# A change to a kernel

A Trainium2 kernel in raw Bass. Each change is traced through the code before it is run; then its result is given, and at the end why.

## The inputs

From the reference program:

~~~python
kernel_name = 'mk_prb_d1_jaxref_r8_b80a78'
~~~

The reference program's inputs, by name, type and shape:

~~~text
L0_attn_x: float32 [2, 2048, 128]
L0_attn_W_spin: float32 [128, 128]
L0_attn_b_spin: float32 [128]
L0_attn_W_global: float32 [128, 128]
L0_attn_W_J: float32 [128, 128]
L0_attn_beta: float32 [1]
L0_ffn_Wg: float32 [16, 128]
L0_ffn_bg: float32 [16]
L0_ffn_Wgu: float32 [16, 128, 256]
L0_ffn_bgu: float32 [16, 256]
L0_ffn_Wd: float32 [16, 128, 128]
L0_ffn_bd: float32 [16, 128]
~~~

## The kernel

This version passes the check below. Parts that the changes do not touch are left out, as marked.

~~~python
from contextlib import ExitStack
import concourse.bass as bass
from concourse import mybir
F32 = mybir.dt.float32
F32R = mybir.dt.float32r
BF16 = mybir.dt.bfloat16
U32 = mybir.dt.uint32
I32 = mybir.dt.int32
ALU = mybir.AluOpType
ACT = mybir.ActivationFunctionType
AX = mybir.AxisListType
P = 128
# ... lines 13 to 15 left out
def build(nc, x, W_spin, b_spin, W_global, W_J, beta, Wg, bg, Wgu, bgu, Wd, bd, out):
    NB, N, D = x.shape
    NE, _, F2 = Wgu.shape
    F = F2 // 2
    assert D == P and F == P and N == 2048 and NB == 2 and NE == 16
    TB = N // P
    NT = NB * TB
    CB = TB // 4
    NCH = NT // 4
    NSB = NCH
    STEPS = NSB * TB
    NSLOT_TILES = 2 * NT + NE
    NG = NSLOT_TILES // 4
    WC = F2 + D
    AC = D + NE
    SCALE = 1.0 / float(D) ** 0.5
# ... lines 32 to 34 left out
    MOE_AT = 5 * TB
    x_v = x.rearrange("b (p t) d -> b p t d", p=P)
    out_v = out.rearrange("b (p t) d -> b p t d", p=P)
    slots_x = nc.dram_tensor("slots_x", [NSLOT_TILES * P, D], F32, kind="Internal").ap()
    slots_y = nc.dram_tensor("slots_y", [NSLOT_TILES * P, D], F32, kind="Internal").ap()
    slots_x_v = slots_x.rearrange("(s p) d -> p s d", p=P)
    slots_y_v = slots_y.rearrange("(s p) d -> p s d", p=P)
    with ExitStack() as ctx:
        def sb(name, shape, dt=F32):
            return ctx.enter_context(nc.sbuf_tensor(name, shape, dt))
        def over(*groups):
            for group in groups[:-1]:
                with ExitStack() as turn:
                    yield [turn.enter_context(nc.sbuf_tensor(*t)) for t in group]
            yield [sb(*t) for t in groups[-1]]
# ... lines 50 to 56 stand in the diff
        (late,), (rows1,) = over((("late", [P, 2 * TB * D], F32),), (("rows1", [P, 2, TB, D], F32R),))
        rows = [sb("rows0", [P, 2, TB, D], F32R), rows1]
        gq = sb("gq", [P, 3, 2, 512], F32R)
        sl = sb("sl", [P, NT, AC])
        field, logit = sl[:, :, 0:D], sl[:, :, D:AC]
        (w3_st,), (ph,) = over((("w3_st", [P, 4, P], F32),), (("ph", [P, RING, 512], F32R),))
        (wg_f,), (pl,) = over((("wg_f", [NE, P], F32),), (("pl", [P, RING, 512], F32R),))
# ... lines 64 to 70 stand in the diff
        ident = sb("ident", [P, P])
        onesr = sb("onesr", [P, P], F32R)
        tri = sb("tri", [P, P], BF16)
        onesb = sb("onesb", [P, P], BF16)
# ... lines 75 to 78 left out
        AEh, AEl = sb("AEh", [P, NB, D + 2], F32R), sb("AEl", [P, NB, D], F32R)
# ... lines 80 to 83 left out
        stats = sb("stats", [P, NT, 6])
        mv = sb("mv", [P, NT, 2])
        rstd = sb("rstd", [P, NT])
        shift = sb("shift", [P, NT])
        epsc = sb("epsc", [P, 1])
        xsum = sb("xsum", [P, NB, CB + 1])
        mx4 = sb("mx4", [P, 4, 4])
        rden = sb("rden", [P, 4])
        w_slot = sb("w_slot", [P, NG, 4])
        warm = sb("warm", [P, 1])
        iot = sb("iot", [P, NSLOT_TILES], I32)
        mk = sb("mk", [P, 8, NT])
        w12 = sb("w12", [P, 2, NT])
        posu = sb("posu", [P, 2, NT], U32)
# ... lines 98 to 104 stand in the diff
        bufs = [late[:, 512 * k:512 * k + 512] for k in range(8)]
        KEY, OH1, OH2, TOT, INC, RANK = (w.rearrange("p (t e) -> p t e", t=NT) for w in bufs[0:6])
        MASK = bufs[6].rearrange("p (e t) -> p e t", e=NE)
        count_of = bufs[5][0:1, 0:NSLOT_TILES]
        small = bufs[7][:, 0:5 * NE].rearrange("p (k e) -> p k e", e=NE)
        rev, j128 = bufs[7][:, 5 * NE:6 * NE], bufs[7][:, 6 * NE:6 * NE + NT]
        def slot_hl(k):
            return tuple(w[:, k].rearrange("p (a b) -> p a b", a=4) for w in (ph, pl))
        slotT = [slot_hl(0), slot_hl(1)]
# ... lines 114 to 117 left out
        MX = PS[:, 4:6]
        O = PS[:, 6:8]
        T = MX
        ld_x = [sem(f"ld_x{c}") for c in range(NCH)]
        ld_w, ld_g, ld_o = sem("ld_w"), sem("ld_g"), sem("ld_o")
        ld_b, ld_e, ld_e0 = sem("ld_b"), sem("ld_e"), sem("ld_e0")
        consts, route_consts, zeroed = sem("consts"), sem("route_consts"), sem("zeroed")
        dchain = sem("dchain")
        dev_in, dev_out, rstd_ready = sem("dev_in"), sem("dev_out"), sem("rstd_ready")
        xn_ready = [sem("xn_ready0"), sem("xn_ready1")]
        folded, turned_w, w_out = sem("folded"), sem("turned_w"), sem("w_out")
        w_cut, bend_fill, bend_out = sem("w_cut"), sem("bend_fill"), sem("bend_out")
        h_fill, h_out, h_cut = sem("h_fill"), sem("h_out"), sem("h_cut")
        row_h, row_l = [sem("row_h0"), sem("row_h1")], [sem("row_l0"), sem("row_l1")]
        s_fill, s_hi, s_lo = sem("s_fill"), sem("s_hi"), sem("s_lo")
        exp_done, pv_done = sem("exp_done"), sem("pv_done")
        mx_fill, mx_free = sem("mx_fill"), sem("mx_free")
        nmz_ready, cr_done = sem("nmz_ready"), sem("cr_done")
        e_fill, e_free = sem("e_fill"), sem("e_free")
        mean_ready, grow_ready = sem("mean_ready"), sem("grow_ready")
        o_hi, o_lo = sem("o_hi"), sem("o_lo")
        tanh_ready = sem("tanh_ready")
        wfold, w_row, w_hi, w_lo = sem("wfold"), sem("w_row"), sem("w_hi"), sem("w_lo")
        b_one, bd_hi, bd_lo, wbd_clear, wbd_in = sem("b_one"), sem("bd_hi"), sem("bd_lo"), sem("wbd_clear"), sem("wbd_in")
        dlt, exp_dlt = sem("dlt"), sem("exp_dlt")
        oh_ready, routed, eid_ready, route_done = sem("oh_ready"), sem("routed"), sem("eid_ready"), sem("route_done")
        scat = [sem("scat0"), sem("scat1")]
        weights_in, w_kept, ones_in = sem("weights_in"), sem("w_kept"), sem("ones_in")
        route_dve, route_pool = sem("route_dve"), sem("route_pool")
        xg_in = [sem("xg_in0"), sem("xg_in1")]
        y_out = [sem("y_out0"), sem("y_out1")]
        t_fill, t_hi, t_lo = sem("t_fill"), sem("t_hi"), sem("t_lo")
# ... lines 150 to 157 stand in the diff
        GLOBAL_AT = {11: 0, 13: 1}
        COUNT_AT = {17: 0, 19: 1}
        def field_at(i):
            k, r = divmod(i - 24, TB)
            return (k, r // 2) if k >= 0 and r in (0, 2) and k not in (4, 7) else None
        def query_at(i):
            return i // TB + 2 if i % TB == 12 and i // TB + 2 < NSB else None
        s_order = [("T", 0), ("T", 1), ("T", 2), ("G", 0), ("T", 3), ("G", 1)]
        e_order = [("S", 0, h) for h in range(8)]
        for i in range(STEPS):
            if i == MOE_AT:
                e_order += [("F", 4, 0), ("F", 4, 1)]
            s_order.append(("X", i))
            if i in TURN_AT:
                s_order.append(("T", TURN_AT[i]))
# ... lines 173 to 178 left out
            if i in COUNT_AT:
                e_order.append(("R", COUNT_AT[i]))
            if field_at(i):
                e_order.append(("F", *field_at(i)))
# ... lines 183 to 190 stand in the diff
            return range(-(-4 * j // 3), -(-4 * (j + 1) // 3)) if j < 12 else ()
        def rows_fill(g):
            return g if isinstance(g, int) and g < 2 else 2 * g - 2
        def gated_fill(g):
            return g + NG if isinstance(g, int) and g >= NG - 2 else 2 * g + 3
        def bc(ap, shape, at):
            return ap.unsqueeze(at).broadcast_to(shape)
        def tiles4(ap):
            return ap.rearrange("p (a b) -> p a b", a=4)
        block = ctx.enter_context(nc.Block())
        @block.sync
        def _(sp):
            with nc.allow_non_contiguous_dma(reason="small vectors"):
                def load_x(c):
                    b, t = c // CB, 4 * (c % CB)
                    sp.dma_start(xn[:, 4 * c:4 * c + 4], x_v[b][:, t:t + 4]).then_inc(ld_x[c], 16)
                load_x(0)
                sp.dma_start(w3_st[:, 0], W_spin).then_inc(ld_w, 16)
                sp.dma_start(spinT[:, 0:1], b_spin.unsqueeze(1)).then_inc(ld_w, 16)
                sp.dma_start(w3_st[:, 1], W_J).then_inc(ld_w, 16)
                load_x(1)
                sp.dma_start(w3_st[0:NE, 3], Wg).then_inc(ld_g, 16)
                sp.dma_start(wg_f[:, 0:1], bg.unsqueeze(1)).then_inc(ld_g, 16)
                sp.dma_start(w3_st[:, 2], W_global).then_inc(ld_g, 16)
                load_x(2)
                load_x(3)
                sp.dma_start(betac[:], beta.partition_broadcast(P)).then_inc(ld_o, 16)
                for c in range(CB, NCH):
                    load_x(c)
                sp.dma_start(b_st[:, 0:F2], bgu).then_inc(ld_b, 16)
                sp.dma_start(b_st[:, F2:WC], bd).then_inc(ld_b, 16)
                sp.dma_start(w_f[:, :, 0:F2], Wgu.rearrange("e k n -> k e n")).then_inc(ld_e, 16)
                sp.dma_start(wgu0, Wgu[:, 0].partition_broadcast(P)).then_inc(ld_e0, 16)
                sp.dma_start(w_f[:, :, F2:WC], Wd.rearrange("e k n -> k e n")).then_inc(ld_e, 16)
# ... lines 225 to 231 stand in the diff
                sp.wait_ge(bd_hi, 1)
                sp.wait_ge(bd_lo, 1)
# ... lines 234 to 249 stand in the diff
                def results_out(g, u):
                    sp.wait_ge(y_ready, g - 1)
                    sp.dma_start(slots_y_v[:, bass.ds(4 * g - 8, 4)], xy[:, 2 + u]).then_inc(y_out[u], 16)
                rows_in(0, 0)
                rows_in(1, 1)
                with sp.Fori(1, NG // 2 - 1) as j:
                    for u in range(2):
                        rows_in(2 * j + u, u)
# ... lines 258 to 270 stand in the diff
        def _(pool):
            g = nc.gpsimd
            g.memset(ident[:], 0.0).then_inc(consts, 1)
            g.memset(epsc[:], EPS).then_inc(consts, 1)
            g.memset(bend[:, 0:1], 0.0).then_inc(consts, 1)
            pool.wait_ge(consts, 3)
            g.affine_select(out=ident[:], in_=ident[:], compare_op=ALU.not_equal, fill=1.0, base=0,
                            pattern=[[-1, P]], channel_multiplier=1).then_inc(consts, 1)
            g.memset(tri[:], 1.0).then_inc(consts, 1)
            pool.wait_ge(consts, 5)
            g.affine_select(out=tri[:], in_=tri[:], compare_op=ALU.is_gt, fill=0.0, base=0,
                            pattern=[[1, P]], channel_multiplier=-1).then_inc(consts, 1)
# ... lines 283 to 289 stand in the diff
            g.memset(AEh[0:1, :, D:D + 1].bitcast(F32), 1.0).then_inc(consts, 1)
            g.memset(wbd[:].bitcast(F32), 0.0).then_inc(wbd_clear, 1)
            def rows_hi(c):
                g.tensor_copy(rows[c // CB][:, 0, 4 * (c % CB):4 * (c % CB) + 4], xn[:, 4 * c:4 * c + 4]).then_inc(row_h[c // CB], 1)
            def rows_lo(c):
                b, t = c // CB, 4 * (c % CB)
                g.tensor_tensor(rows[b][:, 1, t:t + 4], xn[:, 4 * c:4 * c + 4], rows[b][:, 0, t:t + 4].bitcast(F32),
                                ALU.subtract).then_inc(row_l[b], 1)
            for c in range(CB):
                pool.wait_ge(xn_ready[0], c + 1)
                rows_hi(c)
# ... lines 301 to 304 left out
            for k in range(4):
                q = slice(k * NE // 4, (k + 1) * NE // 4)
                g.tensor_tensor(w_f[:, q, 0:F2], w_f[:, q, 0:F2], wgu0[:, q], ALU.subtract).then_inc(wfold, 1)
            pool.wait_ge(wfold, 4)
            g.memset(MASK, 1.0).then_inc(route_consts, 1)
            g.tensor_scalar(rev, iot[:, 0:NE], -1.0, float(NE), ALU.mult, ALU.add).then_inc(route_consts, 1)
            g.tensor_scalar(j128, iot[:, 0:NT], float(P), None, ALU.mult).then_inc(route_consts, 1)
# ... lines 312 to 314 left out
            for k in range(4):
                q = slice(k * NE // 4, (k + 1) * NE // 4)
                g.tensor_copy(wh[:, q], w_f[:, q]).then_inc(w_hi, 1)
                pool.wait_ge(w_hi, k + 1)
                g.tensor_tensor(wl[:, q], w_f[:, q], wh[:, q].bitcast(F32), ALU.subtract).then_inc(w_lo, 1)
            full, flat = [P, NT, NE], [P, NE, NT]
            for c in range(2):
                pool.wait_ge(route_dve, c + 1)
                g.tensor_tensor(KEY, KEY, bc(rev, full, 1), ALU.mult).then_inc(route_pool, 1)
            pool.wait_ge(route_dve, 3)
            g.tensor_tensor(ohb.rearrange("p (t e) -> p t e", t=NT), OH1, OH2, ALU.add).then_inc(oh_ready, 1)
            INC_E, TOT_E = (w.rearrange("p (e t) -> p e t", e=NE) for w in (bufs[4], bufs[3]))
            pool.wait_ge(route_dve, 4)
            g.tensor_tensor(INC_E, INC_E, TOT_E, ALU.subtract).then_inc(route_pool, 1)
            pool.wait_ge(route_dve, 5)
            pool.wait_ge(route_pool, 3)
            g.tensor_tensor(INC_E, INC_E, bc(small[:, 4], flat, 2), ALU.add).then_inc(route_pool, 1)
# ... lines 332 to 334 left out
            pool.wait_ge(zeroed, 16)
            pool.wait_ge(s_hi, s_no["T", NCH - 1] + 1)
            for c in range(2):
                if c:
                    pool.wait_ge(route_done, 1)
                    for k in range(CB, NCH):
                        t = 4 * (k - CB)
                        pool.wait_ge(row_h[1], k - CB + 1)
                        g.tensor_tensor(rows[1][:, 1, t:t + 4, 1:D], xn[:, TB + t:TB + t + 4, 1:D],
                                        rows[1][:, 0, t:t + 4, 1:D].bitcast(F32), ALU.subtract)
                    g.memset(rows[1][:, 0, :, 0:1].bitcast(F32), 1.0)
                    g.memset(rows[1][:, 1, :, 0:1].bitcast(F32), 0.0).then_inc(row_l[1], 1)
                    pool.wait_ge(scat[0], 16 * NT)
# ... lines 348 to 350 left out
                for t in range(NT):
                    pool.indirect_dma_start(slots_x, bass.IndirectOffsetOnAxis(ap=posu[:, c, t:t + 1], axis=0),
                                            xn[:, t], None).then_inc(scat[c], 16)
            def weights_out(n):
                u = n % 2
                pool.wait_ge(xg_in[u], 16 * (n // 2 + 1))
                g.tensor_copy(w_slot[:, n], xy[:, u, :, 0]).then_inc(w_kept, 1)
                pool.wait_ge(w_kept, n + 1)
                g.memset(xy[:, u, :, 0], 1.0).then_inc(ones_in, 1)
            weights_out(0)
# ... lines 361 to 387 stand in the diff
            def three(o, ah, al, bh, bl, start=True, stop=True):
                mm(o, ah, bh, start=start, stop=False)
                mm(o, ah, bl, start=False, stop=False)
# ... lines 391 to 396 left out
            def e_bank(*use):
                n = e_no[use]
# ... lines 399 to 401 left out
            def mx_bank(k, q):
                n = mx_no(k, q)
                if n >= 2:
                    before, use = divmod(n - 2, 17)
                    if use == 16:
                        pe.wait_ge(cr_done, before + 1)
# ... lines 408 to 410 left out
            pe.wait_ge(consts, 4)
# ... lines 412 to 416 left out
            turn(O[:, 0, 2 * P:3 * P], w3_st[:, 2], ident[:]).then_inc(turned_w, 1)
            mm(O[:, 1, 0:P], w3_st[:, 1], spinT[:], start=True, stop=True).then_inc(bend_fill, 1)
            def turn_tokens(c):
                o = s_bank("T", c)
                pe.wait_ge(xn_ready[c // CB], c % CB + 1)
# ... lines 422 to 424 left out
            def queries(k):
                o = s_bank("G", k)
                b, c = k // CB, k % CB
                pe.wait_ge(s_lo, s_no["T", k] + 1)
# ... lines 429 to 452 left out
            def spins_and_logits(b, h):
                o = e_bank("S", b, h)
                pe.wait_ge(s_lo, s_no["T", CB * b + h // 2] + 1)
# ... lines 456 to 459 left out
                m.then_inc(e_fill, 1)
            pe.wait_ge(w_cut, 1)
            for c in range(CB):
                pe.wait_ge(s_hi, s_no["T", c] + 1)
                if c == 2:
                    queries(1)
                for a in range(4):
                    maxima(0, 4 * c + a, a, c)
                    if a % 2:
# ... lines 469 to 474 stand in the diff
                o = s_bank("X", i)
                if j == 0:
                    pe.wait_ge(cr_done, k + 1)
                    if b and k == CB:
                        pe.wait_ge(s_lo, s_no["T", NCH - 1] + 1)
                three(o, xT[b][:, 0, j * P:(j + 1) * P], xT[b][:, 1, j * P:(j + 1) * P],
                      gq[:, k % 3, 0], gq[:, k % 3, 1]).then_inc(s_fill, 1)
            def values(i):
                k, j = divmod(i, TB)
                b = k // CB
                if j == 0 and k >= 2:
                    pe.wait_ge(o_lo, k - 1)
                if j == 0 and k in (5, 6):
                    pe.wait_ge(y_ready, NG)
                if k == 0 and j % 4 == 0:
                    pe.wait_ge(row_l[0], j // 4 + 1)
                if k == CB and j == 0:
                    pe.wait_ge(row_l[1], 1)
                pe.wait_ge(s_lo, s_no["X", i] + 1)
                m = three(O[:, k % 2], rows[b][:, 0, j], rows[b][:, 1, j], ph[:, i % RING], pl[:, i % RING],
                          start=j == 0, stop=j == TB - 1)
                m.then_inc(pv_done, 1)
            def global_row(b):
                o = e_bank("M", b)
                pe.wait_ge(mean_ready, b + 1)
                mm(o[:, 0:P], mean_bc[:], Cg[:], start=True, stop=True).then_inc(e_fill, 1)
            def count_pairs(k):
                o = e_bank("R", k)
                pe.wait_ge(oh_ready, 1)
                mm(o, (onesb, tri)[k][:], ohb, start=True, stop=True).then_inc(e_fill, 1)
            def fields(k, h):
                o = e_bank("F", k, h)
                b = k // CB
                pe.wait_ge(o_lo, k + 1)
                pe.wait_ge(grow_ready, b + 1)
                for a in range(2):
                    w, q = D + 2, slice((2 * h + a) * P, (2 * h + a + 1) * P)
                    mm(o[:, a * w:(a + 1) * w], oTh[:, q], AEh[:, b], start=True, stop=False)
                    mm(o[:, a * w:(a + 1) * w], oTl[:, q], AEh[:, b], start=False, stop=False)
                    m = mm(o[:, a * w:a * w + D], oTh[:, q], AEl[:, b], start=False, stop=True)
                m.then_inc(e_fill, 1)
            def step(i):
                k, j = divmod(i, TB)
# ... lines 518 to 522 left out
                if k + 1 < NSB:
                    for q in maxima_at(j):
                        maxima(k + 1, q, q // 4, q % 4)
                    if j == 13:
# ... lines 527 to 532 stand in the diff
                    global_row(GLOBAL_AT[i])
                if i in COUNT_AT:
                    count_pairs(COUNT_AT[i])
                if field_at(i):
                    fields(*field_at(i))
            for i in range(MOE_AT):
                step(i)
            wh2, wl2, wbd2 = (w[:].rearrange("p e n -> p (e n)") for w in (wh, wl, wbd))
            def experts_of(g, table, top):
                _, columns = nc.values_load_multi_w_load_instructions(
# ... lines 543 to 553 stand in the diff
                    cols = bass.ds(e, F2)
                    m = three(PS[:, 2 * u + a // 2, (a % 2) * F2:(a % 2 + 1) * F2], xh[:, a], xl[:, a], wh2[:, cols], wl2[:, cols])
                m.then_inc(gu_done, 1)
            def turn_gated(g, u, bank):
                pe.wait_ge(ga_ready, g + 1)
                for a in range(4):
                    m = turn(T[:, bank, a * P:(a + 1) * P], gu_sb[:, u, 1, a * P:(a + 1) * P], ident[:])
                m.then_inc(t_fill, 1)
            def down(u, at_w, at_b):
                gh, gl = gatedT[u]
                for a in range(4):
                    cols = bass.ds(at_w[a] + F2, D)
                    o = O[:, u, a * P:(a + 1) * P]
                    mm(o, onesr[:], wbd2[:, bass.ds(at_b[a], D)], start=True, stop=False)
                    m = three(o, gh[:, a], gl[:, a], wh2[:, cols], wl2[:, cols], start=False)
                m.then_inc(y_done, 1)
            TOP_W, TOP_B = (NE - 1) * WC, (NE - 1) * D
            def expert_step(g, u, rows=True, results=True):
                columns = experts_of(g, 0, TOP_W)
                if results:
                    down_w, down_b = experts_of(g - 2, 0, TOP_W), experts_of(g - 2, 1, TOP_B)
                pe.wait_ge(t_lo, rows_fill(g) + 1)
                if rows:
                    turn_slots(1 - u, 0, g + 2)
                gate_up(u, columns)
                turn_gated(g - 1, 1 - u, 1 if rows else 0)
# ... lines 580 to 596 stand in the diff
            expert_step(2, 0)
            expert_step(3, 1)
            with pe.Fori(2, NG // 2 - 1) as j:
                expert_step(2 * j, 0)
                expert_step(2 * j + 1, 1)
            expert_step(NG - 2, 0)
            expert_step(NG - 1, 1, rows=False)
            at_w, at_b = experts_of(NG - 2, 0, TOP_W), experts_of(NG - 2, 1, TOP_B)
            pe.wait_ge(t_lo, gated_fill(NG - 2) + 1)
            down(0, at_w, at_b)
            turn_gated(NG - 1, 1, 1)
            at_w, at_b = experts_of(NG - 1, 0, TOP_W), experts_of(NG - 1, 1, TOP_B)
            pe.wait_ge(t_lo, gated_fill(NG - 1) + 1)
            down(1, at_w, at_b)
            pe.wait_ge(up_ready, NG)
            for i in range(MOE_AT, STEPS):
# ... lines 613 to 615 left out
            fields(7, 0)
            fields(7, 1)
        @block.scalar
        def _(act):
            A = nc.scalar.activation
            def deviation(c):
                act.wait_ge(dev_in, c + 1)
                A(rstd[:, 4 * c:4 * c + 4], mv[:, 4 * c:4 * c + 4, 1], ACT.Sqrt, bias=epsc[:]).then_inc(dev_out, 1)
            def normalise(c):
# ... lines 625 to 627 left out
                ins.then_inc(xn_ready[c // CB], 1)
            def tokens_hi(c):
                n, b = s_no["T", c], c // CB
                act.wait_ge(s_fill, n + 1)
                A(xT[b][:, 0, 512 * (c % CB):512 * (c % CB) + 512], S[:, n % 3], ACT.Identity,
                  accum_out=xsum[:, b, c % CB:c % CB + 1]).then_inc(s_hi, 1)
            def queries_hi(k):
                n = s_no["G", k]
                act.wait_ge(s_fill, n + 1)
                A(gq[:, k % 3, 0], S[:, n % 3], ACT.Copy).then_inc(s_hi, 1)
            def spins_out(b, h):
                act.wait_ge(e_fill, e_no["S", b, h] + 1)
                t = b * TB + 2 * h
                A(sl[:, t:t + 2], E[:, 0:2 * AC].rearrange("p (a n) -> p a n", a=2), ACT.Copy).then_inc(e_free, 1)
            act.wait_ge(consts, 3)
# ... lines 643 to 647 left out
            A(wglT[:], O[:, 0, 2 * P:3 * P], ACT.Copy).then_inc(w_out, 1)
            act.wait_ge(bend_fill, 1)
            A(bend[:, 1:P], O[:, 1, 1:P], ACT.Copy, scale=SCALE).then_inc(bend_out, 1)
# ... lines 651 to 657 left out
            A(Cg[:], O[:, 1, 2 * P:3 * P], ACT.Copy).then_inc(h_out, 1)
# ... lines 659 to 663 left out
            A(RGh[:], O[:, 0, 0:AC], ACT.Copy).then_inc(w_out, 1)
# ... lines 665 to 684 left out
            A(warm[:], epsc[:], ACT.Exp)
            def exponent(i):
                n = s_no["X", i]
                act.wait_ge(s_fill, n + 1)
                A(S[:, n % 3], S[:, n % 3], ACT.Exp).then_inc(exp_done, 1)
            def prob_hi(i):
                n = s_no["X", i]
                if i >= RING:
                    act.wait_ge(pv_done, i - RING + 1)
                act.wait_ge(exp_done, i + 1)
                A(ph[:, i % RING], S[:, n % 3], ACT.Copy).then_inc(s_hi, 1)
            def shift_in(k):
                n = mx_no(k, 16)
                act.wait_ge(mx_fill, n + 1)
                A(gq[0:1, k % 3, 0], MX[0:1, n % 2], ACT.Copy).then_inc(cr_done, 1)
            def values_hi(k):
                if k == 0:
# ... lines 702 to 707 stand in the diff
                    act.wait_ge(ld_o, 16)
                A(field[:, 4 * k:4 * k + 4], field[:, 4 * k:4 * k + 4], ACT.Tanh, scale=betac[:]).then_inc(tanh_ready, 1)
            def step(i):
                k, j = divmod(i, TB)
# ... lines 712 to 717 left out
                if j == 13 and k + 1 < NSB:
                    shift_in(k + 1)
                if i in SPIN_AT:
                    spins_out(*SPIN_AT[i])
                if j == 2 and k and k != 5:
# ... lines 723 to 728 stand in the diff
                if 34 <= i < 38:
                    if i == 34:
                        act.wait_ge(route_done, 1)
                    c = i - 34
                    A(rows[1][:, 0, 4 * c:4 * c + 4, 1:D], xn[:, TB + 4 * c:TB + 4 * c + 4, 1:D], ACT.Copy).then_inc(row_h[1], 1)
            shift_in(0)
# ... lines 735 to 745 stand in the diff
                act.wait_ge(t_fill, n + 1)
                A(gatedT[u][0], tiles4(T[:, bank]), ACT.Copy).then_inc(t_hi, 1)
            def sigmoid_half(g, u):
                act.wait_ge(gate_ready, g + 1)
                if not (isinstance(g, int) and g == 0):
                    act.wait_ge(ga_ready, g)
                A(th[:], gu_sb[:, u, 0], ACT.Tanh, scale=ALPHA).then_inc(th_ready, 1)
            def y_copy(g, u):
                act.wait_ge(y_done, g + 1)
                if g >= 2:
                    act.wait_ge(y_out[u], 16 * (g // 2))
# ... lines 757 to 765 stand in the diff
                u, more = n % 2, int(n + 1 < NG)
                if more:
                    rows_hi(2 * n, 0, n + 1, 1 - u)
# ... lines 769 to 772 left out
            y_copy(NG - 2, 0)
            gated_hi(2 * NG - 1, 1, NG - 1, 1)
            y_copy(NG - 1, 1)
            for i in range(MOE_AT, STEPS):
# ... lines 777 to 780 left out
        def _(dve):
            v = nc.vector
            count = [0]
            def link(ins):
                count[0] += 1
                ins.then_inc(dchain, 1)
                dve.wait_ge(dchain, count[0])
            def moments(c):
                dve.wait_ge(ld_x[c], 16)
# ... lines 790 to 802 left out
            def lo(use, dst, high):
                n = s_no[use]
                dve.wait_ge(s_hi, n + 1)
                v.tensor_tensor(dst, S[:, n % 3], high.bitcast(F32), ALU.subtract).then_inc(s_lo, 1)
# ... lines 807 to 820 left out
            def mean_step(b):
                dve.wait_ge(s_hi, s_no["T", CB * b + CB - 1] + 1)
                link(v.tensor_reduce(xsum[:, b, CB:CB + 1], xsum[:, b, 0:CB], AX.X, ALU.add))
                link(v.tensor_scalar(xsum[:, b, CB:CB + 1], xsum[:, b, CB:CB + 1], 1.0 / N, None, ALU.mult))
                v.tensor_scalar(mean_bc[:], ident[:], 0.0, xsum[:, b, CB:CB + 1], ALU.mult, ALU.add).then_inc(mean_ready, 1)
            def global_in(b):
                dve.wait_ge(e_fill, e_no["M", b] + 1)
                dve.wait_ge(w_cut, 1)
                v.tensor_tensor(grow[:, b], E[0:1, 0:P], brow[:], ALU.add).then_inc(e_free, 1)
                dve.wait_ge(e_free, e_no["M", b] + 1)
                link(v.tensor_copy(AEh[0:1, b, 0:D], grow[:, b]))
                v.tensor_tensor(AEl[0:1, b], grow[:, b], AEh[0:1, b, 0:D].bitcast(F32), ALU.subtract).then_inc(grow_ready, 1)
            def values_lo(k):
                dve.wait_ge(o_hi, k + 1)
                v.tensor_tensor(oTl[:], O[:, k % 2], oTh[:].bitcast(F32), ALU.subtract).then_inc(o_lo, 1)
            def combine(k, h):
                w = D + 2
                dve.wait_ge(e_fill, e_no["F", k, h] + 1)
                parts = E[:, 0:2 * w].rearrange("p (a n) -> p a n", a=2)
                link(v.reciprocal(rden[:, 2 * h:2 * h + 2], parts[:, :, D]))
                for a in range(2):
                    t = 4 * k + 2 * h + a
                    ins = v.scalar_tensor_tensor(out=field[:, t], in0=parts[:, a, 0:D], scalar=rden[:, 2 * h + a:2 * h + a + 1],
# ... lines 844 to 847 left out
            v.tensor_scalar(spinT[:, 1:P], w3_st[:, 0, 1:P], w3_st[:, 0, 0:1], None, ALU.subtract).then_inc(folded, 1)
            inverse(0)
            dve.wait_ge(ld_g, 48)
            v.tensor_scalar(wg_f[:, 1:P], w3_st[0:NE, 3, 1:P], w3_st[0:NE, 3, 0:1], None, ALU.subtract).then_inc(folded, 1)
# ... lines 852 to 859 left out
            v.tensor_tensor(Hl[:], O[:, 1, P:2 * P], Hh[:].bitcast(F32), ALU.subtract).then_inc(h_cut, 1)
# ... lines 861 to 865 left out
            for b in range(NB):
                ins = v.tensor_tensor(AEl[:, b], O[:, 0, 0:D], AEh[:, b, 0:D].bitcast(F32), ALU.subtract)
# ... lines 868 to 886 left out
            dve.wait_ge(consts, 13)
# ... lines 888 to 890 left out
            v.tensor_scalar(up_bias, up_bias, 1.0, None, ALU.add).then_inc(b_one, 1)
# ... lines 892 to 896 left out
            def route(piece):
                if piece == 0:
                    dve.wait_ge(e_free, e_no["S", 1, 7] + 1)
                    dve.wait_ge(route_consts, 4)
                    link(v.tensor_reduce(mk[:, 0], logit, AX.X, ALU.max))
                    v.tensor_tensor(KEY, logit, bc(mk[:, 0], full, 2), ALU.is_equal).then_inc(route_dve, 1)
# ... lines 903 to 907 left out
                elif piece == 2:
                    link(v.tensor_reduce(mk[:, 2], logit, AX.X, ALU.max))
                    v.tensor_tensor(KEY, logit, bc(mk[:, 2], full, 2), ALU.is_equal).then_inc(route_dve, 1)
                    v.tensor_tensor(mk[:, 4], mk[:, 2], mk[:, 0], ALU.subtract).then_inc(dlt, 1)
                elif piece == 3:
                    dve.wait_ge(route_pool, 2)
                    link(v.tensor_reduce(mk[:, 3], KEY, AX.X, ALU.max))
                    v.tensor_tensor(OH2, KEY, bc(mk[:, 3], full, 2), ALU.is_equal).then_inc(route_dve, 1)
# ... lines 916 to 920 left out
                elif piece == 5:
                    dve.wait_ge(e_fill, e_no["R", 0] + 1)
                    v.tensor_copy(TOT_E, E.rearrange("p (t e) -> p e t", t=NT)).then_inc(e_free, 1)
                    dve.wait_ge(e_free, e_no["R", 0] + 1)
                    link(v.tensor_tensor_scan(INC_F, bufs[6], TOT_F, 0.0, ALU.mult, ALU.add))
                    v.tensor_copy(small[:, 0], INC_E[:, :, NT - 1]).then_inc(route_dve, 1)
# ... lines 927 to 930 left out
                elif piece == 7:
                    link(v.memset(small[:, 2], 1.0))
                    link(v.tensor_tensor_scan(ends[:], small[:, 2], small[:, 1], 0.0, ALU.mult, ALU.add))
                    link(v.tensor_tensor(small[:, 3], ends[:], small[:, 1], ALU.subtract))
                    v.tensor_scalar(small[:, 4], small[:, 3], float(P), None, ALU.mult).then_inc(route_dve, 1)
                elif piece == 8:
                    dve.wait_ge(e_fill, e_no["R", 1] + 1)
                    dve.wait_ge(route_pool, 4)
                    v.tensor_tensor(RANK, E.rearrange("p (t e) -> p t e", t=NT), INC_E.rearrange("p e t -> p t e"),
                                    ALU.add).then_inc(e_free, 1)
                    dve.wait_ge(e_free, e_no["R", 1] + 1)
                    v.tensor_copy(small[:, 0], small[:, 1]).then_inc(route_dve, 1)
                elif piece in (9, 10):
                    c = piece - 9
                    dve.wait_ge(route_pool, 5 + c)
                    link(v.tensor_reduce(mk[:, 6], (KEY, TOT)[c], AX.X, ALU.add))
                    v.tensor_copy(posu[:, c], mk[:, 6]).then_inc(routed, 1)
                    dve.wait_ge(routed, c + 1)
                elif piece == 11:
                    link(v.tensor_tensor(at_or_after, bc(iot[0:1, :], size, 2), bc(ends[0:1, 0:NE - 1], size, 1), ALU.is_ge))
                elif piece == 12:
                    link(v.tensor_reduce(count_of, at_or_after, AX.X, ALU.add))
                    v.tensor_scalar(eid[:, 0], count_of, float(WC), None, ALU.mult)
                    v.tensor_scalar(eid[:, 1], count_of, float(D), None, ALU.mult).then_inc(eid_ready, 1)
                    dve.wait_ge(eid_ready, 1)
                    v.tensor_copy(small[:, 0], small[:, 1]).then_inc(route_done, 1)
# ... lines 957 to 971 stand in the diff
                        queries_lo(query_at(i - 1))
                if k + 1 < NSB:
                    for q in maxima_at(j):
# ... lines 975 to 985 left out
                if i == 12:
                    mean_step(1)
                if i == 13:
# ... lines 989 to 994 stand in the diff
            dve.wait_ge(bd_hi, 1)
            v.tensor_tensor(bd_hl[1], b_st[:, F2:WC], bd_hl[0].bitcast(F32), ALU.subtract).then_inc(bd_lo, 1)
# ... lines 997 to 1002 stand in the diff
                t3 = PS[:, 2 * u:2 * u + 2].rearrange("p b (a f s) -> p (b a) f s", a=2, s=2)
                gate, up = (gu_sb[:, u, s].rearrange("p (a f) -> p a f", a=4) for s in range(2))
                v.tensor_scalar(gate, t3[:, :, :, 0], LIMIT, 0.5, ALU.min, ALU.mult).then_inc(gate_ready, 1)
                v.tensor_scalar(up, t3[:, :, :, 1], 1.0 - LIMIT, 1.0 + LIMIT, ALU.max, ALU.min).then_inc(up_ready, 1)
            def gated(g, u):
                dve.wait_ge(th_ready, g + 1)
# ... lines 1009 to 1027 stand in the diff
                expert_step(2 * j, 0)
                expert_step(2 * j + 1, 1)
            expert_step(NG - 2, 0)
            expert_step(NG - 1, 1, rows=False)
            gated(NG - 1, 1)
            slot_lo(2 * NG - 1, 1, gatedT[1])
            for i in range(MOE_AT, STEPS):
                step(i)
            prob_lo(STEPS - 1)
# ... lines 1037 to 1044 stand in the diff
    import numpy as _np
    import concourse.bacc as _bacc
    from concourse import mybir as _mybir
    from concourse.bass_utils import run_bass_kernel_spmd as _run
# ... lines 1049 to 1059 left out
~~~

## The check

Each version is built for the chip and then run in the instruction-level simulator with its race detector on. The run must end, and the outputs must be finite and agree with the reference within bounds. A version can fail by a data race, a semaphore race, a deadlock, NaN or inf, wrong values, a read of memory that it has not written, or a refusal by the build. The simulator fills memory that was never written with NaN and refuses most reads of bytes that still belong to an earlier tile. The race detector takes semaphore waits and drains, with what follows from them, as order. Queue order serves between TensorE's matmuls and transposes, except in the row-tile case below; on another engine it does not order a compute instruction's write after an earlier compute instruction's read, whatever the distance. It also counts as data races, when nothing orders them, two engines on one PSUM bank and 32-partition quadrant, reads included; two matmuls from different row tiles of one tiling mode into one bank and quadrant; and two Pool instructions in which different Q7 cores both read or both write the same 16 partitions, the cores being counted from each operand's start partition. A wait on an engine's compute instruction covers its earlier compute instructions. Most reads of SBUF or PSUM bytes last written under another tensor's name are refused, padding included.

## Change 1, to the kernel above

~~~diff
--- before.py
+++ after.py
@@ -50,7 +50,7 @@
         def sem(name):
             return ctx.enter_context(nc.semaphore(name))
         xn = sb("xn", [P, NT, D])
-        (late_out,), (gu_sb, xy), (xT0,) = over((("late_out", [P, NSB - 2, 4, D], F32),),
+        (made, gy), (gu_sb, xy), (xT0,) = over((("made", [P, 6, 4, D], F32), ("gy", [P, 2, 4, D], F32)),
                                                 (("gu_sb", [P, 2, 2, 512], F32), ("xy", [P, 4, 4, D], F32)),
                                                 (("xT0", [P, 2, N], F32R),))
         xT = [xT0, sb("xT1", [P, 2, N], F32R)]
@@ -64,7 +64,7 @@
         wh = sb("wh", [P, NE, WC], F32R)
         (w_f,), (wl,) = over((("w_f", [P, NE, WC], F32),), (("wl", [P, NE, WC], F32R),))
         wbd = sb("wbd", [P, NE, D], F32R)
-        early_out = sb("early_out", [P, 2, 4, D])
+        xs = sb("xs", [P, 2, 4, D])
         oTh, oTl = sb("oTh", [P, 512], F32R), sb("oTl", [P, 512], F32R)
         nmz = sb("nmz", [P, 4, P])
         th = sb("th", [P, 512])
@@ -98,7 +98,7 @@
         ends = sb("ends", [P, NE])
         eid = sb("eid", [1, 2, NSLOT_TILES], I32)
         b_st = th[0:NE, 0:WC]
-        ohb = early_out[:, 1].rearrange("p a d -> p (a d)").bitcast(BF16)[:, 0:NT * NE]
+        ohb = xs[:, 1].rearrange("p a d -> p (a d)").bitcast(BF16)[:, 0:NT * NE]
         bd_hl = [oTh[0:NE, 0:D], oTl[0:NE, 0:D]]
         mean_bc = wglT
         wgu0 = late[:].rearrange("p (e n) -> p e n", e=NE)
@@ -150,8 +150,8 @@
         gu_done, y_done = sem("gu_done"), sem("y_done")
         gate_ready, up_ready, ga_ready = sem("gate_ready"), sem("up_ready"), sem("ga_ready")
         th_ready, au_ready, y_ready = sem("th_ready"), sem("au_ready"), sem("y_ready")
-        gat = [[sem(f"gat{c}{p}") for p in range(2)] for c in range(2)]
-        fin_ready = sem("fin_ready")
+        gat = [sem(f"gat{k}") for k in range(NSB)]
+        x_added, both_added, fin_ready = sem("x_added"), sem("both_added"), sem("fin_ready")
         stored = [sem("stored0"), sem("stored1")]
         TURN_AT = {i: 4 + i for i in range(4)}
         SPIN_AT = {2 + h: (1, h) for h in range(8)}
@@ -183,8 +183,6 @@
         e_order += [("F", 7, 0), ("F", 7, 1)]
         s_no = {u: n for n, u in enumerate(s_order)}
         e_no = {u: n for n, u in enumerate(e_order)}
-        def out_tokens(k):
-            return early_out[:, k] if k < 2 else late_out[:, k - 2]
         def mx_no(k, q):
             return k * 17 + q
         def maxima_at(j):
@@ -225,7 +223,7 @@
                 sp.wait_ge(consts, 10)
                 sp.dma_start(
                     slots_x.rearrange("(p r) d -> p (r d)", p=P).rearrange("p (a n) -> p a n", n=4 * D),
-                    bc(early_out[:, 0].rearrange("p a d -> p (a d)"), [P, NSLOT_TILES // 4, 4 * D], 1)).then_inc(zeroed, 16)
+                    bc(xs[:, 0].rearrange("p a d -> p (a d)"), [P, NSLOT_TILES // 4, 4 * D], 1)).then_inc(zeroed, 16)
                 sp.wait_ge(b_one, 1)
                 sp.wait_ge(wfold, 4)
                 sp.dma_start(w_f[0:1, :, 0:F2], b_st[:, 0:F2]).then_inc(w_row, 16)
@@ -234,16 +232,20 @@
                 sp.wait_ge(wbd_clear, 1)
                 sp.dma_start(wbd[0:1].bitcast(F32), bd_hl[0].bitcast(F32)).then_inc(wbd_in, 16)
                 sp.dma_start(wbd[1:2].bitcast(F32), bd_hl[1].bitcast(F32)).then_inc(wbd_in, 16)
+                def tokens_in(k):
+                    if k >= 2:
+                        sp.wait_ge(x_added, k - 1)
+                    sp.dma_start(xs[:, k % 2], x_v[k // CB][:, 4 * (k % CB):4 * (k % CB) + 4]).then_inc(ld_x[k], 16)
+                sp.wait_ge(zeroed, 16)
+                tokens_in(0)
+                sp.wait_ge(e_fill, e_no["R", 1] + 1)
+                for k in range(1, 5):
+                    tokens_in(k)
                 for c in range(2):
                     sp.wait_ge(scat[c], 16 * NT)
                 sp.wait_ge(s_fill, s_no["X", CB * TB - 1] + 1)
                 for u in range(2):
                     sp.dma_start(xy[:, u], slots_x_v[:, 4 * u:4 * u + 4]).then_inc(xg_in[u], 16)
-                def tokens_in(k):
-                    sp.dma_start(out_tokens(k), x_v[k // CB][:, 4 * (k % CB):4 * (k % CB) + 4]).then_inc(ld_x[k], 16)
-                sp.wait_ge(zeroed, 16)
-                tokens_in(0)
-                tokens_in(1)
                 def rows_in(g, u):
                     sp.wait_ge(t_fill, rows_fill(g) + 1)
                     sp.dma_start(xy[:, u], slots_x_v[:, bass.ds(4 * g + 8, 4)]).then_inc(xg_in[u], 16)
@@ -258,13 +260,13 @@
                         results_out(2 * j + u, u)
                 for g in range(NG - 2, NG + 2):
                     results_out(g, g % 2)
-                for u in range(2):
-                    sp.wait_ge(y_out[u], 16 * (NG // 2))
-                for k in range(2, NSB):
-                    tokens_in(k)
+                tokens_in(5)
+                tokens_in(6)
                 for k in range(NSB):
+                    if k == 4:
+                        tokens_in(7)
                     sp.wait_ge(fin_ready, k + 1)
-                    sp.dma_start(out_v[k // CB][:, 4 * (k % CB):4 * (k % CB) + 4], out_tokens(k)).then_inc(stored[k % 2], 16)
+                    sp.dma_start(out_v[k // CB][:, 4 * (k % CB):4 * (k % CB) + 4], made[:, k % 6]).then_inc(stored[k % 2], 16)
                 sp.wait_ge(stored[0], 16 * (NSB // 2))
                 sp.wait_ge(stored[1], 16 * (NSB // 2))
         @block.gpsimd
@@ -283,7 +285,7 @@
             g.memset(onesb[:], 1.0).then_inc(consts, 1)
             g.memset(onesr[:].bitcast(F32), 1.0).then_inc(consts, 1)
             g.iota(iot[:], [[1, NSLOT_TILES]], base=0, channel_multiplier=0).then_inc(consts, 1)
-            g.memset(early_out[:, 0], 0.0).then_inc(consts, 1)
+            g.memset(xs[:, 0], 0.0).then_inc(consts, 1)
             g.memset(nmz[:], 0.0).then_inc(consts, 1)
             g.memset(AEh[:, :, D:D + 2].bitcast(F32), 0.0).then_inc(consts, 1)
             pool.wait_ge(consts, 12)
@@ -361,27 +363,23 @@
             weights_out(1)
             for n in range(NG):
                 u = n % 2
+                if n + 2 < NG:
+                    weights_out(n + 2)
                 pool.wait_ge(up_ready, n + 1)
                 pool.wait_ge(gate_ready, n + 1)
                 g.tensor_tensor(gu_sb[:, u, 1], gu_sb[:, u, 1], gu_sb[:, u, 0], ALU.mult).then_inc(au_ready, 1)
-                if n + 2 < NG:
-                    weights_out(n + 2)
             pool.wait_ge(y_out[0], 16 * (NG // 2))
             pool.wait_ge(y_out[1], 16 * (NG // 2))
-            def gather(c, k):
-                if c == 0:
-                    pool.wait_ge(ld_x[k], 32)
-                else:
-                    pool.wait_ge(gat[0][k % 2], 64 * (k // 2 + 1))
-                for t in range(4):
-                    pool.indirect_dma_start(out_tokens(k)[:, t], None, slots_y,
-                                            bass.IndirectOffsetOnAxis(ap=posu[:, c, 4 * k + t:4 * k + t + 1], axis=0),
-                                            compute_op=ALU.add).then_inc(gat[c][k % 2], 16)
-            gather(0, 0)
             for k in range(NSB):
-                if k + 1 < NSB:
-                    gather(0, k + 1)
-                gather(1, k)
+                for c in range(2):
+                    if c and k >= 2:
+                        pool.wait_ge(both_added, k - 1)
+                    if c == 0 and k >= 6:
+                        pool.wait_ge(stored[k % 2], 16 * (k // 2 - 2))
+                    for t in range(4):
+                        pool.indirect_dma_start((made[:, k % 6], gy[:, k % 2])[c][:, t], None, slots_y,
+                                                bass.IndirectOffsetOnAxis(ap=posu[:, c, 4 * k + t:4 * k + t + 1], axis=0)
+                                                ).then_inc(gat[k], 16)
         @block.tensor
         def _(pe):
             mm, turn = nc.tensor.matmul, nc.tensor.transpose
@@ -469,6 +467,11 @@
                         spins_and_logits(0, 2 * c + a // 2)
             pe.wait_ge(consts, 13)
             shift_row(0)
+            def turn_slots(u, bank, count):
+                pe.wait_ge(ones_in, count)
+                for a in range(4):
+                    m = turn(T[:, bank, a * P:(a + 1) * P], xy[:, u, a], ident[:])
+                m.then_inc(t_fill, 1)
             def score(i):
                 k, j = divmod(i, TB)
                 b = k // CB
@@ -527,6 +530,10 @@
                         shift_row(k + 1)
                 if i >= LAG and not MOE_AT <= i < MOE_AT + LAG:
                     values(i - LAG)
+                if i in (MOE_AT - 2, MOE_AT - 1):
+                    if i == MOE_AT - 2:
+                        pe.wait_ge(cr_done, MOE_AT // TB + 1)
+                    turn_slots(i % 2, i % 2, i % 2 + 1)
                 if i in SPIN_AT:
                     spins_and_logits(*SPIN_AT[i])
                 if i in GLOBAL_AT:
@@ -543,11 +550,6 @@
                     eid[0:1, table, bass.ds(4 * g, 4)], engines=(mybir.EngineType.PE,), min_val=0, max_val=top,
                     skip_runtime_bounds_check_because="the chip's own list of experts")
                 return columns
-            def turn_slots(u, bank, count):
-                pe.wait_ge(ones_in, count)
-                for a in range(4):
-                    m = turn(T[:, bank, a * P:(a + 1) * P], xy[:, u, a], ident[:])
-                m.then_inc(t_fill, 1)
             def gate_up(u, columns):
                 xh, xl = slotT[u]
                 for a, e in enumerate(columns):
@@ -580,17 +582,15 @@
                 if results:
                     down(u, down_w, down_b)
             values(MOE_AT - 2)
-            pe.wait_ge(cr_done, MOE_AT // TB + 1)
-            turn_slots(0, 0, 1)
-            turn_slots(1, 1, 2)
             values(MOE_AT - 1)
-            fields(4, 0)
+            pe.wait_ge(eid_ready, 1)
+            columns = experts_of(0, 0, TOP_W)
             pe.wait_ge(w_lo, 4)
             pe.wait_ge(wbd_in, 32)
-            pe.wait_ge(eid_ready, 1)
             pe.wait_ge(t_lo, rows_fill(0) + 1)
             pe.wait_ge(s_lo, s_no["X", MOE_AT - 1] + 1)
-            gate_up(0, experts_of(0, 0, TOP_W))
+            gate_up(0, columns)
+            fields(4, 0)
             fields(4, 1)
             pe.wait_ge(e_free, e_no["F", 4, 1] + 1)
             expert_step(1, 1, results=False)
@@ -702,6 +702,11 @@
                     act.wait_ge(wbd_in, 32)
                 act.wait_ge(pv_done, TB * (k + 1))
                 A(oTh[:], O[:, k % 2], ACT.Copy).then_inc(o_hi, 1)
+            def rows_hi(n, bank, g, u):
+                if not (isinstance(g, int) and g < 2):
+                    act.wait_ge(gu_done, g - 1)
+                act.wait_ge(t_fill, n + 1)
+                A(slotT[u][0], tiles4(T[:, bank]), ACT.Copy).then_inc(t_hi, 1)
             def squash(k):
                 act.wait_ge(e_free, e_no["F", k, 1] + 1)
                 if k == 0:
@@ -723,6 +728,9 @@
                     values_hi(k - 1)
                 if j == 12 and k and k != 5:
                     squash(k - 1)
+                if i in (MOE_AT - 2, MOE_AT - 1):
+                    act.wait_ge(pv_done, i - 1)
+                    rows_hi(i % 2, i % 2, i % 2, i % 2)
                 if i == 14:
                     act.wait_ge(dlt, 1)
                     A(mk[:, 5], mk[:, 4], ACT.Exp).then_inc(exp_dlt, 1)
@@ -735,11 +743,6 @@
             for i in range(MOE_AT):
                 step(i)
             values_hi(4)
-            def rows_hi(n, bank, g, u):
-                if not (isinstance(g, int) and g < 2):
-                    act.wait_ge(gu_done, g - 1)
-                act.wait_ge(t_fill, n + 1)
-                A(slotT[u][0], tiles4(T[:, bank]), ACT.Copy).then_inc(t_hi, 1)
             def gated_hi(n, bank, g, u):
                 if not (isinstance(g, int) and g < 2):
                     act.wait_ge(y_done, g - 1)
@@ -757,9 +760,6 @@
                 for a in range(4):
                     ins = A(xy[:, 2 + u, a], O[:, u, a * P:(a + 1) * P], ACT.Copy, scale=w_slot[:, g, a:a + 1])
                 ins.then_inc(y_ready, 1)
-            act.wait_ge(pv_done, MOE_AT)
-            rows_hi(0, 0, 0, 0)
-            rows_hi(1, 1, 1, 1)
             sigmoid_half(0, 0)
             squash(4)
             for n in range(1, NG):
@@ -957,15 +957,30 @@
             size = [1, NSLOT_TILES, NE - 1]
             at_or_after = late[0:1, 0:NSLOT_TILES * (NE - 1)].rearrange("p (t e) -> p t e", e=NE - 1)
             ROUTE_AT = {10: 0, 12: 1, 13: 2, 15: 3, 17: 4, 18: 5, 19: 6, 20: 7, 22: 8, 24: 9, 25: 10, 27: 11, 29: 12}
+            def slot_lo(n, bank, pair):
+                dve.wait_ge(t_hi, n + 1)
+                v.tensor_tensor(pair[1], tiles4(T[:, bank]), pair[0].bitcast(F32), ALU.subtract).then_inc(t_lo, 1)
+            def add_x(k):
+                dve.wait_ge(ld_x[k], 32)
+                dve.wait_ge(tanh_ready, k + 1)
+                f = field[:, 4 * k:4 * k + 4]
+                v.tensor_tensor(f, f, xs[:, k % 2], ALU.add).then_inc(x_added, 1)
+            def add_both(k):
+                dve.wait_ge(gat[k], 128)
+                v.tensor_tensor(made[:, k % 6], made[:, k % 6], gy[:, k % 2], ALU.add).then_inc(both_added, 1)
             def finish(k):
-                dve.wait_ge(gat[1][k % 2], 64 * (k // 2 + 1))
-                dve.wait_ge(tanh_ready, k + 1)
-                v.tensor_tensor(out_tokens(k), out_tokens(k), field[:, 4 * k:4 * k + 4], ALU.add).then_inc(fin_ready, 1)
-            FINISH_AT = {MOE_AT + 13 + 6 * k: k for k in range(6)}
+                dve.wait_ge(both_added, k + 1)
+                dve.wait_ge(x_added, k + 1)
+                v.tensor_tensor(made[:, k % 6], made[:, k % 6], field[:, 4 * k:4 * k + 4], ALU.add).then_inc(fin_ready, 1)
+            ADD_X_AT = {40: 0, 54: 1, 66: 2, 78: 3, 83: 4, 110: 5, 126: 6}
+            BOTH_AT = {MOE_AT + 10 + 6 * k: k for k in range(7)}
+            FINISH_AT = {MOE_AT + 11 + 6 * k: k for k in range(7)}
             def step(i):
                 k, j = divmod(i, TB)
                 if i and i != MOE_AT:
                     prob_lo(i - 1)
+                    if i == MOE_AT - 1:
+                        slot_lo(0, 0, slotT[0])
                     if i - 1 in TURN_AT:
                         tokens_lo(TURN_AT[i - 1])
                     if query_at(i - 1):
@@ -989,6 +1004,10 @@
                     global_in(1)
                 if i in ROUTE_AT:
                     route(ROUTE_AT[i])
+                if i in ADD_X_AT:
+                    add_x(ADD_X_AT[i])
+                if i in BOTH_AT:
+                    add_both(BOTH_AT[i])
                 if i in FINISH_AT:
                     finish(FINISH_AT[i])
             v.tensor_copy(bd_hl[0], b_st[:, F2:WC]).then_inc(bd_hi, 1)
@@ -997,6 +1016,7 @@
             for i in range(MOE_AT):
                 step(i)
             prob_lo(MOE_AT - 1)
+            slot_lo(1, 1, slotT[1])
             values_lo(4)
             def gate_up(g, u):
                 dve.wait_ge(gu_done, g + 1)
@@ -1009,19 +1029,14 @@
                 dve.wait_ge(au_ready, g + 1)
                 v.scalar_tensor_tensor(out=gu_sb[:, u, 1], in0=th[:], scalar=1.0, in1=gu_sb[:, u, 1],
                                        op0=ALU.add, op1=ALU.mult).then_inc(ga_ready, 1)
-            def slot_lo(n, bank, pair):
-                dve.wait_ge(t_hi, n + 1)
-                v.tensor_tensor(pair[1], tiles4(T[:, bank]), pair[0].bitcast(F32), ALU.subtract).then_inc(t_lo, 1)
             def expert_step(g, u, rows=True):
                 gated(g - 1, 1 - u)
                 if rows:
                     slot_lo(2 * g, 0, slotT[1 - u])
                 gate_up(g, u)
                 slot_lo(2 * g + (1 if rows else 0), 1 if rows else 0, gatedT[1 - u])
-            slot_lo(0, 0, slotT[0])
-            slot_lo(1, 1, slotT[1])
+            gate_up(0, 0)
             combine(4, 0)
-            gate_up(0, 0)
             combine(4, 1)
             expert_step(1, 1)
             with dve.Fori(1, NG // 2 - 1) as j:
@@ -1037,8 +1052,12 @@
             values_lo(7)
             combine(7, 0)
             combine(7, 1)
-            finish(6)
-            finish(7)
+            add_both(7)
+            dve.wait_ge(both_added, NSB)
+            dve.wait_ge(ld_x[7], 32)
+            link(v.tensor_tensor(made[:, 1], made[:, 1], xs[:, 1], ALU.add))
+            dve.wait_ge(tanh_ready, NSB)
+            v.tensor_tensor(made[:, 1], made[:, 1], field[:, NT - 4:NT], ALU.add).then_inc(fin_ready, 1)
 _INS = ["L0_attn_x", "L0_attn_W_spin", "L0_attn_b_spin", "L0_attn_W_global", "L0_attn_W_J", "L0_attn_beta",
         "L0_ffn_Wg", "L0_ffn_bg", "L0_ffn_Wgu", "L0_ffn_bgu", "L0_ffn_Wd", "L0_ffn_bd"]
 def kernel(**inputs):
~~~

### Trace

1. The diff, hunk by hunk.
- `late_out` becomes `made` [P,6,4,D] plus `gy` [P,2,4,D], over `gu_sb`, `xy`, `xT0`.
- `early_out` is renamed `xs`; `ohb` aliases `xs[:, 1]`.
- `gat` becomes one semaphore per k; `x_added`, `both_added` are new; `out_tokens` goes.
- SP: zeroing reads `xs[:, 0]`; `tokens_in(0..4)` move before the `scat` waits, into `xs[:, k % 2]`; 5, 6, 7 come later; the `y_out` waits go; stores read `made[:, k % 6]`.
- Pool: `weights_out(n + 2)` moves before the multiply; gathers become plain copies into `made` and `gy`.
- PE: `turn_slots` runs in steps 78, 79 into `T` (PSUM banks 4, 5); `gate_up(0)` precedes `fields(4, 0)`.
- ACT: `rows_hi` runs in steps 78, 79 behind `pv_done >= i - 1`; the wait `pv_done >= MOE_AT` goes.
- DVE: `slot_lo(0)`, `slot_lo(1)` move earlier; `add_x`, `add_both`, new `finish` and tail; `gate_up(0, 0)` precedes `combine(4, 0)`.

2. Constants and space. TB=16, NT=32, CB=4, NSB=8, STEPS=128, NSLOT_TILES=80, NG=20, MOE_AT=80. `made`+`gy` take 8·4·128·4 = 16384 B per partition. `xT0` takes 2·2048·4 = 16384 B; `gu_sb`+`xy` take 8192+8192. The new group fits exactly. It overlays as `made[0:4]` on `gu_sb`, `made[4:6]` on `xy[0:2]`, `gy` on `xy[2:4]`. The lines that set RING and LAG are left out. The printed `values(MOE_AT - 2)` and `values(MOE_AT - 1)` after the loop, with one `values` per step, give LAG=2.

3. Early `rows_hi`: can it overwrite `ph` slots 0 and 1 while they are live? `slotT[u]` is `ph[:, u]`, `pl[:, u]`. `values(i)` reads `ph[:, i % RING]`. In ACT step 78, `act.wait_ge(pv_done, 77)` covers values 0..76, and slot 0 is written. In step 79, `pv_done >= 78` covers 0..77, and slot 1 is written. Safety needs 77, 78, 79 away from slot 0 and 78, 79 away from slot 1. With RING=4: 76→0, 77→1, 78→2, 79→3, so each wait is exactly the last reader of its slot. With RING=3, 78→0 would collide. The passing code uses `slotT` at slots 0, 1 and `gatedT` besides, and the value is not printed, so no fault follows from the printed lines. `pl[:, 0]` is written by `slot_lo(0)` after `t_hi >= 1`, which inherits the `pv_done` wait.

4. Bank use of `T` in steps 78, 79. `T = MX`. PE waits `cr_done >= 6`: `shift_in(0..5)`, the last at step 64+13=77. That ACT read of `MX[0:1, n % 2]` has n = 5·17+16 = 101, bank 5. For bank 4, the last maximum is q=15, n=100, read by DVE in left-out lines. `shift_row(5)` turns the negated maxima, so `cr_done` 6 follows that read if it waits on `nmz_ready`, and the passing code relied on the same wait for the same banks. `maxima_at(14)` and `maxima_at(15)` are empty, and no maximum is issued until step 80. ACT's step 77 needs only `s_fill` and `mx_fill` from PE's step 77, so there is no cycle.

5. SP hoist: deadlock? PE step 78 needs `ones_in >= 1`, which needs `xg_in[0]`. That is issued after `tokens_in(4)`, which waits `x_added >= 3`. `add_x(2)` is at DVE step 66 and needs `tanh_ready >= 3`. `squash(k-1)` runs at j=12, so tanh counts arrive at steps 28, 44, 60, 76. ADD_X_AT 40, 54, 66, 78 each lie after them. The SP wait `s_fill` for X63 also precedes step 78. `add_x(3)` at 78 needs `tokens_in(3)` (`x_added >= 2`), already issued. `add_x(4)` at 83 needs `squash(4)`, run before ACT's expert loop. `add_x(5)` at 110: `squash(5)` at 108. `add_x(6)` at 126: `squash(6)` at 124. All are met.

6. `xs` reuse. `tokens_in(0)` follows `zeroed >= 16`, so the zeroing read has finished. `tokens_in(1)` overwrites `ohb`. `e_fill >= e_no["R",1]+1` covers both `count_pairs` matmuls, and these waited `oh_ready` on Pool's write. For k≥2, `x_added >= k-1` covers `add_x(k-2)`, the last reader of that half. `ld_x[k]` reaches 32 with one DMA after the first load, which DVE's `moments` consumed at 16. `tokens_in(1)` is behind route pieces on DVE, so the two increments are ordered. `tokens_in(5)` waits 4 and `tokens_in(6)` waits 5 (step 83). `tokens_in(7)` waits 6 (step 110), placed after store 3.

7. SP tail against Pool and DVE. Finish k is at step 91+6k: 91 … 127 for k=0..6. `add_both` k is at 90+6k. Gather k=6, c=0 waits `stored[0] >= 16` (store 0) and k=7 waits `stored[1] >= 16` (store 1). Can a different DMA meet that count? Store 2 also increments `stored[0]`. It is issued after `fin_ready >= 3`, and SP has no wait on `stored[0]` between store 0 and store 2. The only waits on `stored` in SP are the final two. Nothing else waits on store 0's completion before store 2: finish(2) depends on `gat[2]`, `both_added`, `x_added`. So both DMAs can be in flight on `stored[0]`, and store 4 too. The Trainium skill page "DMA: Bandwidth & Descriptors" states that with two DMAs in flight on one semaphore, a wait for 16 can be filled by the later DMA's early engine completions, and that HWDGE completion is not in issue order. Pool's wait for k=6 comes after `both_added >= 4` (k=5, c=1), step 108. Finish(2) is at step 103, so store 2 is not ordered after Pool's wait. `pool.wait_ge(stored[0], 16)` can be met by mixed increments, and the gather then overwrites `made[:, 0]` while store 0 may still read it. The same holds for `stored[1] >= 16` with stores 1 and 3. In the passing code the only waits on `stored` are for the full 64.

8. Gathers otherwise. Pool starts after `y_out` reaches 160 on both, so all reads of `xy[2:4]` have finished. The reads of `gu_sb` and `xy[0:2]` precede the last `down` and `y_copy`. `gat[k]` gets 8×16 = 128, waited only in full. `gy[:, k % 2]` reuse waits `both_added >= k-1`, its last reader. Every byte of `made[k % 6]` and `gy` is written under those names before `add_both`. The tail uses `made[:, 1]` = 7 % 6, with `both_added >= 8` and a `link` between same-engine operations.

9. Reordered Pool and PE work. `weights_out(n+2)` waits `xg_in` from `rows_in(n)`, which waits `t_fill >= rows_fill(n)+1`. For n=0, 1 that is 1, 2, given at steps 78, 79. For n=2 it is 3, from `turn_slots` in PE `expert_step(1)`, which needs `ones_in >= 3`, already given at n=0. No cycle appears. `gate_up(0)` writes banks 0, 1 after `s_lo` of X79. DVE's `gate_up(0, 0)` then `combine(4, 0)` matches PE's new order. `fields(4, 0)` waits `o_lo >= 5` from `values_lo(4)`, earlier on DVE.

10. Weighing. Steps 2, 4, 5, 6, 8, 9 close. Step 3 depends on an unprinted RING, and its waits fit RING=4 exactly. The fault shown by printed lines is step 7: a partial wait on `stored[k % 2]` with later stores unordered against it. The wait itself is reached before the gather's write into `made`, so it should be reported as a semaphore race ahead of any data race. The forecast is a semaphore race.

Verdict before the run: it fails with a semaphore race (chance of passing: 22 in 100).

### Result

The version failed with a semaphore race.

~~~text
SemaphoreRace: Pool (I-770) waits for semaphore $200 stored0 >= 16, which can be met by SP (I-171) (incremented it to 16) and also by SP (I-175) (incremented it to 32): on hardware the wait may pass after either.
~~~

## Trying a fix

Step 7 found this. I-770 is Pool's `stored[0]` wait before gather 6. I-171 is SP's store 0, reaching 16, and I-175 is store 2, reaching 32. Stores 0 and 1 each need a semaphore of their own; gather 7's wait has the same slip.

~~~diff
--- before.py
+++ after.py
@@ -153,5 +153,5 @@
         gat = [sem(f"gat{k}") for k in range(NSB)]
         x_added, both_added, fin_ready = sem("x_added"), sem("both_added"), sem("fin_ready")
-        stored = [sem("stored0"), sem("stored1")]
+        stored = [sem("stored0"), sem("stored1"), sem("stored2")]
         TURN_AT = {i: 4 + i for i in range(4)}
         SPIN_AT = {2 + h: (1, h) for h in range(8)}
@@ -267,7 +267,8 @@
                         tokens_in(7)
                     sp.wait_ge(fin_ready, k + 1)
-                    sp.dma_start(out_v[k // CB][:, 4 * (k % CB):4 * (k % CB) + 4], made[:, k % 6]).then_inc(stored[k % 2], 16)
-                sp.wait_ge(stored[0], 16 * (NSB // 2))
-                sp.wait_ge(stored[1], 16 * (NSB // 2))
+                    sp.dma_start(out_v[k // CB][:, 4 * (k % CB):4 * (k % CB) + 4], made[:, k % 6]).then_inc(stored[min(k, 2)], 16)
+                sp.wait_ge(stored[0], 16)
+                sp.wait_ge(stored[1], 16)
+                sp.wait_ge(stored[2], 16 * (NSB - 2))
         @block.gpsimd
         def _(pool):
@@ -376,5 +377,5 @@
                         pool.wait_ge(both_added, k - 1)
                     if c == 0 and k >= 6:
-                        pool.wait_ge(stored[k % 2], 16 * (k // 2 - 2))
+                        pool.wait_ge(stored[k - 6], 16)
                     for t in range(4):
                         pool.indirect_dma_start((made[:, k % 6], gy[:, k % 2])[c][:, t], None, slots_y,
~~~

Stores 0 and 1 now count alone on `stored[0]` and `stored[1]`, so 16 means that exact store has landed. Stores 2 to 7 share `stored[2]`, waited on only at its full 96. One semaphore is added, and $200 leaves room below 256. The remaining risk is a second fault behind the first, such as an unprinted `RING` that does not suit the early `rows_hi`. That risk looks small, so a pass is likely. Chance of passing: 84 in 100.

The patched version passed the check.

The run confirms that the named count on `stored[0]` was the fault; its twin on `stored[1]` went in the same run and was not tested alone. The patched version was not run on a chip. The patch cures the fault: one store alone can meet each of Pool's waits. It adds one semaphore and gives up no overlap and no part of the change. The pass also means that an unsuitable `RING`, the forecast's guess at a left-out line, did not show in the check.

## Why change 1 failed

On a semaphore that only DMAs increment, an increment that a wait does not count is safe only when it is ordered after that wait, or after the increments that the wait counted. Here it was ordered after neither.

The Trainium skill, "DMA: Bandwidth & Descriptors", gives the reason: a later DMA's early engine completions can fill the count. By that page a chip is exposed too (not run). Before the change, only full totals were awaited on `stored`.

The trace in hindsight. Step 7 decided it, and its statements about the waits on `stored` hold, as do the DVE steps 103 and 108.

Step 3 rested on the left-out `RING`, step 4 on left-out DVE reads of `MX`, and step 2 on an inferred `LAG`. The patched version keeps those lines, so the simulator's check raises nothing there; that settles nothing about the chip.

To carry over. When a change adds a wait below the final total on a semaphore that several DMAs increment, check whether a later DMA on it is ordered after the wait, or after the completion of the DMAs that the wait counts. If it is ordered after neither, the count does not identify those DMAs.
